# 16-bit transposes of the quantised weights and activations, with fewer and larger PSUM evacuations

A Trainium2 kernel in raw Bass, reviewed for correctness before it was run.

## The reference

~~~python
import numpy as np
import jax
import jax.numpy as jnp
def _softmax(x, axis=-1):
    return jax.nn.softmax(x, axis=axis)
def _gelu(x):
    return jax.nn.gelu(x, approximate=True)
def _silu(x):
    return jax.nn.silu(x)
def _sigmoid(x):
    return jax.nn.sigmoid(x)
def _layernorm(x, axis=-1, eps=1e-05):
    m = jnp.mean(x, axis=axis, keepdims=True)
    v = jnp.var(x, axis=axis, keepdims=True)
    return (x - m) / jnp.sqrt(v + eps)
def _scatter_add(tgt, idx, src, axis=0):
    return tgt.at[idx].add(src)
def _segment_sum(src, seg, n):
    return jax.ops.segment_sum(src, seg, n)
kernel_name = 'mk_xattn_ffn_d1_seqx_r8_8a0d96'
def setup_inputs(seed: int=0):
    np.random.seed(seed)
    _w = jnp.asarray
    def _rec_inputs():
        import jax
        import jax.numpy as jnp
        _rk = jax.random.key(seed)
        x = 7.22e-05 + 1 * jax.random.normal(jax.random.fold_in(_rk, 1), (16, 64, 256), jnp.float32)
        _lenS = 64 - jax.random.randint(jax.random.fold_in(_rk, 7), (16,), 0, max(1, 64 // 4) + 1, jnp.int32)
        _lenS2 = 64 - jax.random.randint(jax.random.fold_in(_rk, 8), (16,), 0, max(1, 64 // 4) + 1, jnp.int32)
        _ctx_2048P = jax.random.normal(jax.random.fold_in(_rk, 11), (16, 16, 256), jnp.float32)
        _ctx_2048c = jax.random.dirichlet(jax.random.fold_in(_rk, 511), 0.3 * jnp.ones((16,), jnp.float32), (16, 64))
        _ctx_2048t = jnp.einsum('bsk,bkd->bsd', _ctx_2048c, _ctx_2048P)
        _ctx_2048t = _ctx_2048t * jax.lax.rsqrt(jnp.mean(jnp.square(_ctx_2048t)) + 1e-12) * 0.953939
        ctx_2048 = 4.13588e-05 + 0.999923 * (_ctx_2048t + 0.3 * jax.random.normal(jax.random.fold_in(_rk, 611), (16, 64, 256), jnp.float32))
        return (x, ctx_2048)
    x, ctx_2048 = _rec_inputs()
    def _L0_xattn_setup():
        import jax, jax.numpy as jnp
        import numpy as np
        N_HEAD = 8
        key = jax.random.key(seed)
        k1, k2, k3 = jax.random.split(key, 3)
        B, D, L = (4, 128, 256)
        q = jax.random.normal(k1, (B, D, L), dtype=jnp.float32)
        k = jax.random.normal(k2, (B, D, L), dtype=jnp.float32)
        v = jax.random.normal(k3, (B, D, L), dtype=jnp.float32)
        gamma = jnp.ones((), dtype=jnp.float32)
        return {'q': q, 'k': k, 'v': v, 'gamma': gamma}
    _L0_xattn_all = _L0_xattn_setup()
    _L0_xattn_in = {k: v for k, v in _L0_xattn_all.items() if k in ('gamma',)}
    del _L0_xattn_all
    def _L0_ffn_setup():
        import jax, jax.numpy as jnp
        import numpy as np
        EPS = 1e-05
        RMS_EPS = 1e-06
        def activation_quant(x, num_bits=8):
            qn = -2 ** (num_bits - 1)
            qp = 2 ** (num_bits - 1) - 1
            xf = x.astype(jnp.float32)
            s = qp / jnp.clip(jnp.max(jnp.abs(xf), axis=-1, keepdims=True), EPS, None)
            return (jnp.clip(jnp.round(xf * s), qn, qp) / s).astype(x.dtype)
        def weight_quant(w):
            wf = w.astype(jnp.float32)
            s = 1.0 / jnp.clip(jnp.mean(jnp.abs(wf)), EPS, None)
            return (jnp.clip(jnp.round(wf * s), -1.0, 1.0) / s).astype(w.dtype)
        def bit_linear(x, w):
            qx = x + jax.lax.stop_gradient(activation_quant(x) - x)
            qw = w + jax.lax.stop_gradient(weight_quant(w) - w)
            return jnp.einsum('bsh,oh->bso', qx, qw)
        def rms_norm(x, weight, eps=RMS_EPS):
            xf = x.astype(jnp.float32)
            var = jnp.mean(xf * xf, axis=-1, keepdims=True)
            return weight * (xf * jax.lax.rsqrt(var + eps)).astype(x.dtype)
        key = jax.random.key(seed)
        k1, k2, k3, k4 = jax.random.split(key, 4)
        B, S, H, I = (2, 256, 256, 1024)
        scale = 1.0 / np.sqrt(H)
        return {'x': jax.random.normal(k1, (B, S, H), dtype=jnp.float32), 'w_gate': jax.random.normal(k2, (I, H), dtype=jnp.float32) * scale, 'w_up': jax.random.normal(k3, (I, H), dtype=jnp.float32) * scale, 'w_down': jax.random.normal(k4, (H, I), dtype=jnp.float32) * (1.0 / np.sqrt(I)), 'ln_weight': jnp.ones((I,), dtype=jnp.float32)}
    _L0_ffn_all = _L0_ffn_setup()
    _L0_ffn_in = {k: v for k, v in _L0_ffn_all.items() if k in ('w_gate', 'w_up', 'w_down', 'ln_weight')}
    del _L0_ffn_all
    return {'x': x, 'ctx_2048': ctx_2048, 'L0_xattn_gamma': _L0_xattn_in['gamma'], 'L0_ffn_w_gate': _L0_ffn_in['w_gate'], 'L0_ffn_w_up': _L0_ffn_in['w_up'], 'L0_ffn_w_down': _L0_ffn_in['w_down'], 'L0_ffn_ln_weight': _L0_ffn_in['ln_weight']}
def reference(x, ctx_2048, L0_xattn_gamma, L0_ffn_w_gate, L0_ffn_w_up, L0_ffn_w_down, L0_ffn_ln_weight):
    import jax
    import jax.numpy as jnp
    def _L0_xattn_ref(q, k, v, gamma):
        import jax, jax.numpy as jnp
        import numpy as np
        N_HEAD = 8
        B, Dq, Lq = q.shape
        Dv, Lk = (v.shape[-2], v.shape[-1])
        h = N_HEAD
        dq = Dq // h
        dv = Dv // h
        qh = q.reshape(B, h, dq, Lq)
        kh = k.reshape(B, h, dq, Lk)
        vh = v.reshape(B, h, dv, Lk)
        scale = 1.0 / jnp.sqrt(jnp.asarray(dq, dtype=q.dtype))
        qk = jnp.einsum('bhdq,bhdl->bhql', qh, kh) * scale
        sm = jax.nn.softmax(qk, axis=-1)
        ret = jnp.einsum('bhql,bhdl->bhdq', sm, vh)
        ret = ret.reshape(B, Dv, Lq)
        return gamma * ret
    def _L0_ffn_ref(x, w_gate, w_up, w_down, ln_weight):
        import jax, jax.numpy as jnp
        import numpy as np
        EPS = 1e-05
        RMS_EPS = 1e-06
        def activation_quant(x, num_bits=8):
            qn = -2 ** (num_bits - 1)
            qp = 2 ** (num_bits - 1) - 1
            xf = x.astype(jnp.float32)
            s = qp / jnp.clip(jnp.max(jnp.abs(xf), axis=-1, keepdims=True), EPS, None)
            return (jnp.clip(jnp.round(xf * s), qn, qp) / s).astype(x.dtype)
        def weight_quant(w):
            wf = w.astype(jnp.float32)
            s = 1.0 / jnp.clip(jnp.mean(jnp.abs(wf)), EPS, None)
            return (jnp.clip(jnp.round(wf * s), -1.0, 1.0) / s).astype(w.dtype)
        def bit_linear(x, w):
            qx = x + jax.lax.stop_gradient(activation_quant(x) - x)
            qw = w + jax.lax.stop_gradient(weight_quant(w) - w)
            return jnp.einsum('bsh,oh->bso', qx, qw)
        def rms_norm(x, weight, eps=RMS_EPS):
            xf = x.astype(jnp.float32)
            var = jnp.mean(xf * xf, axis=-1, keepdims=True)
            return weight * (xf * jax.lax.rsqrt(var + eps)).astype(x.dtype)
        h = jax.nn.silu(bit_linear(x, w_gate)) * bit_linear(x, w_up)
        h = rms_norm(h, ln_weight)
        return bit_linear(h, w_down)
    x = x + _L0_xattn_ref(_layernorm(x, axis=-1), ctx_2048, ctx_2048, L0_xattn_gamma)
    x = x + _L0_ffn_ref(_layernorm(x, axis=-1), L0_ffn_w_gate, L0_ffn_w_up, L0_ffn_w_down, L0_ffn_ln_weight)
    return x
_drawn_inputs = setup_inputs
def setup_inputs(seed=0):
    import zlib
    import numpy as np
    out = dict(_drawn_inputs(seed))
    spreads = {'L0_ffn_ln_weight': (1.0, 0.2)}
    factors = {}
    for name, (base, spread) in spreads.items():
        noise = np.random.default_rng([zlib.crc32(name.encode()), seed]).standard_normal(out[name].shape)
        drawn = base * np.exp(spread * noise) if base else spread * noise
        out[name] = jnp.asarray(drawn.astype(out[name].dtype))
    for name, factor in factors.items():
        out[name] = (out[name] * factor).astype(out[name].dtype)
    return out
~~~

## The kernel before

This version passed the check below.

Parts that the change does not touch are left out, as marked.

~~~python
from contextlib import ExitStack
import concourse.bass as bass
from concourse import mybir
ALU = mybir.AluOpType
ACT = mybir.ActivationFunctionType
AX = mybir.AxisListType
F32 = mybir.dt.float32
BF16 = mybir.dt.bfloat16
P = 128
B, D, L = 16, 64, 256
HEADS = 8
DH = D // HEADS
ROWS = B * D
T = ROWS // P
BH = P // DH
HALF = BH // 2
HID = 1024
PARTS = 3
REP = DH * PARTS
STACK = REP * PARTS
STACK_M = STACK + PARTS
A_BANKS = 3
MBUF = 4
QT, LT, KC = L // P, L // P, L // P
IC = HID // P
NBUF = 3
LAG = 14
RING = 8
GROUP = 4
SCALE = float(DH) ** -0.5
EPS = 1e-5
RMS_EPS = 1e-6
QP = 127.0
ROUND = 12582912.0
N_W = float(HID * L)
DMA = 16
PE_CTX, PE_M, PE_OTR, PE_RET, PE_ATR = 15, 21, 64, 70, 82
PE_G0, PE_G1, PE_HTR0, PE_HTR1, PE_DOWN = 86, 88, 105, 108, 113
ACT_CTX, ACT_M, ACT_O, ACT_AQ, ACT_AT = 16, 20, 62, 79, 82
ACT_T0, ACT_T1, ACT_SQ, ACT_HQ, ACT_H0, ACT_H1 = 86, 87, 93, 101, 107, 108
DVE_DEN, DVE_NORM, DVE_X1, DVE_LN, DVE_AGGR, DVE_XN, DVE_AMAX = 64, 66, 69, 69, 70, 73, 73
DVE_GU0, DVE_H0, DVE_GU1, DVE_H1, DVE_HMAX, DVE_OUT = 88, 88, 89, 90, 95, 113
POOL_M, POOL_RSTD = 21, 71
POOL_A, POOL_HW0, POOL_HW1, POOL_CR, POOL_H = 77, 97, 100, 100, 101
SP_LOAD, SP_OUT = -27, 119
QK_AT = (22, 38, 54, 70, 86, 102)
POOL_XHAT, ACT_QK1, POOL_QK1, ACT_QK2, POOL_QK3, SP_STORE = 0, 1, 5, 6, 9, 10
ACT_W = (22, 26, 30)
ACT_WS, WS_STEP, PE_W, DVE_W, POOL_WQ, DVE_WQ, WQ_STEP = 40, 4, 51, 51, 52, 54, 5
PE_WB, WB_STEP, WB_LAG = 56, 2, 0
BANK_CTX, BANK_M, BANK_OTR, BANK_RET, BANK_ATR, BANK_HTR0, BANK_HTR1, BANK_DOWN, BANK_W = 1, 1, 0, 0, 1, 0, 1, 0, 0
FIRST = -BH
PV_LAG = 2
PERIOD = 2 * BH
LAST = (PERIOD * (T - 1) + SP_OUT) // 2 + 2
N = BH * T
def tile_at(m, r):
    u, rest = divmod(m - r, PERIOD)
    return u if rest == 0 and 0 <= u < T else None
def split_at(m, r):
    return QK_AT.index(m - r) + 2 if m - r in QK_AT else None
def half_at(m, r):
    k, rest = divmod(m - r, PERIOD // 2)
    return k if rest == 0 and 0 <= k < 2 * T else None
def unit(n):
    t, i = divmod(n, BH)
    return t, i, HALF * (i // HALF) + 2 * (i % GROUP) + (i % HALF) // GROUP
def build(nc, x, ctx_in, gamma, w_gate, w_up, w_down, ln_weight, out):
    q_scratch = nc.dram_tensor("q_scratch", (T, DH, PARTS, BH, L), BF16, kind="Internal").ap()
    k_scratch = nc.dram_tensor("k_scratch", (T, DH, PARTS, BH, L), BF16, kind="Internal").ap()
# ... lines 71 to 73 left out
    with ExitStack() as ctx:
        def sb(name, shape, dt=F32):
            return ctx.enter_context(nc.sbuf_tensor(name, shape, dt))
        def ps(name):
            return ctx.enter_context(nc.psum_tensor(name, [P, 512], F32))
        def sem(name):
            return ctx.enter_context(nc.semaphore(name))
        x_sb = sb("x_sb", [P, T, L])
        c_sb = sb("c_sb", [P, T, L])
        w_sb = sb("w_sb", [P, 3, HID * L // P])
        lnw = sb("lnw", [P, HID])
        gam = sb("gam", [P, 1])
        ident = sb("ident", [P, P])
        ident_b = sb("ident_b", [P, P], BF16)
        ones = sb("ones", [P, P])
        neg_half = sb("neg_half", [P, T])
        minus_one = sb("minus_one", [P, 1])
        stats = sb("stats", [P, T, 6])
        mv = sb("mv", [P, T, 2])
        rstd = sb("rstd", [P, T])
        shift = sb("shift", [P, T - 2])
        xhat = sb("xhat", [P, 2, L])
        rest = sb("rest", [P, 2, 2, L])
        q_parts = sb("q_parts", [P, T, PARTS, L], BF16)
# ... lines 98 to 114 left out
        xn = sb("xn", [P, L])
        aq = sb("aq", [P, L])
        aT = sb("aT", [P, KC, P], BF16)
        a_max = sb("a_max", [P, 1])
        a_inv = sb("a_inv", [P, 1])
# ... lines 120 to 200 left out
        s_atr = sem("a_transposed")
        s_aT = sem("aT_ready")
        s_tsc = sem("tanh_scale")
        s_g = sem("gate_done")
# ... lines 205 to 213 left out
        s_ysc = sem("y_scale")
        s_hq = sem("h_rounded")
        s_htr = sem("h_transposed")
        s_hT = sem("hT_ready")
        s_hq_last = sem("h_rounded_dve")
        s_hT_last = sem("hT_ready_dve")
        s_y = sem("down_done")
        s_out = sem("out_made")
        s_st = [sem("out_stored0"), sem("out_stored1")]
        s_ws = sem("w_abs_sums")
        s_wt = sem("w_totals")
        s_wm = sem("w_means")
        s_wr = sem("w_rounded")
        s_wq = sem("w_limited")
        s_wtr = sem("w_transposed")
        s_wT = sem("wT_act")
        s_wTd = sem("wT_dve")
        s_dve = sem("dve_chain")
        s_pool = sem("pool_chain")
        block = ctx.enter_context(nc.Block())
        def gate_up(u, c):
            return (psA[0], psA[1]) if (u, c) == (T - 1, 1) else (psG, psU)
        WB = {PE_WB + WB_STEP * k: k for k in range(12)}
        def store(eng, t, k, c):
            src, dst = ((k_parts, k_scratch), (q_parts, q_scratch))[k]
            done = s_parts[t - 1] if t else (s_kst0[c], s_qst0)[k]
            eng.dma_start(dst[t, :, c].rearrange("d b l -> b d l"), src[:, t, c, :]).then_inc(done, DMA)
        def first_rest(eng, t, k):
            eng.wait_ge(s_p1, 2 * t + k + 1)
            eng.tensor_tensor(rest[:, t % 2, k, :], (c_sb[:, t, :], xhat[:, t % 2, :])[k],
                              (k_parts, q_parts)[k][:, t, 0, :], ALU.subtract).then_inc(s_r1, 1)
        def third_part(eng, t, k):
            eng.wait_ge(s_p2, 2 * t + k + 1)
            part = (k_parts, q_parts)[k]
            eng.tensor_tensor(part[:, t, 2, :], rest[:, t % 2, k, :], part[:, t, 1, :], ALU.subtract).then_inc(s_p3, 1)
        def weigh(eng, u, c):
            eng.wait_ge(s_h, 2 * u + c + 1)
            if u:
                eng.wait_ge(s_hq, u)
            else:
                eng.wait_ge(s_lnw, 2 * DMA)
            half = slice(c * 512, (c + 1) * 512)
            eng.tensor_tensor(hw[:, half], h[:, half], lnw[:, half], ALU.mult).then_inc(s_hw, 1)
        def load_k(eng, t, c, units, done):
            row = k_scratch[t, :, c, units].rearrange("d b l -> d (b l)")
            eng.dma_start(k_stack[REP * c:REP * (c + 1), t % NBUF, units].rearrange("p b l -> p (b l)"),
                          row.unsqueeze(1).to_broadcast([DH, PARTS, row.shape[1]])).then_inc(done, DMA)
        def load_q(eng, t, c, units, done):
            rows = q_scratch[t, :, :, units].rearrange("d c b l -> (d c) (b l)")
            eng.dma_start(q_stack[REP * c:REP * (c + 1), t % NBUF, units].rearrange("p b l -> p (b l)"),
                          rows).then_inc(done, DMA)
        def load_ones(eng):
            eng.wait_ge(s_rows, 1)
            eng.dma_start(k_stack[STACK:STACK_M].rearrange("p g b l -> p (g b) l"),
                          one_rows[:, :].unsqueeze(1).to_broadcast([PARTS, NBUF * BH, L])).then_inc(s_ones, DMA)
        @block.sync
        def _(sp):
            for t in range(2):
                sp.dma_start(c_sb[:, t, :], ctx_rows[t]).then_inc(s_c[t], DMA)
# ... lines 273 to 286 left out
            for m in range(2 * FIRST, 2 * LAST):
# ... lines 288 to 303 left out
                if k:
                    t, half = divmod(k, 2)
                    sp.wait_ge(s_mtsb, k + 1)
                    sp.dma_start(q_stack[STACK:STACK_M, t % NBUF, half * HALF:(half + 1) * HALF, :]
# ... lines 308 to 315 left out
        def _(pe):
            read = {}
            def take(bank, reader, count):
                if bank in read:
                    pe.wait_ge(*read[bank])
                read[bank] = (reader, count)
            def keep_clock(count):
                for _ in range(count):
                    pe.matmul(psB[0][:, :], aT[:, 0, :], wgT[:, 0, 0, 0:512], start=True, stop=True)
            pe.wait_ge(s_ident, 2)
            for m in range(2 * FIRST, 2 * LAST):
                n, after = divmod(m, 2)
                if not after and 0 <= n < N:
                    t, i, bh = unit(n)
                    if n == 0:
                        pe.wait_ge(s_first, 2 * PARTS * DMA)
                    if n == HALF or (t and i == 0):
                        pe.wait_ge(s_stack[t % NBUF], 2 * PARTS * DMA * (t // NBUF + 1))
                    if n >= A_BANKS:
                        pe.wait_ge(s_red, n - A_BANKS + 1)
                    for qt in range(QT):
                        mm = pe.matmul(psA[n % A_BANKS][:, qt * L:(qt + 1) * L],
                                       q_stack[0:STACK, t % NBUF, bh, qt * P:(qt + 1) * P],
                                       k_stack[0:STACK, t % NBUF, bh, :], start=True, stop=True)
                    mm.then_inc(s_a, 1)
                b = n - LAG
                if after and 0 <= b < N:
                    t, i, bh = unit(b)
                    if b == 0:
                        pe.wait_ge(s_mrow0, PARTS * DMA)
                    elif i == 0:
                        pe.wait_ge(s_mrow[0], DMA * t)
                    elif i == HALF:
                        pe.wait_ge(s_mrow[1], DMA * (t + 1))
                    if b == 0:
# ... lines 351 to 353 left out
                    for lt in range(LT):
                        mm = pe.matmul(psB[b % 2][:, lt * L:(lt + 1) * L],
                                       k_stack[:, t % NBUF, bh, lt * P:(lt + 1) * P],
                                       q_stack[:, t % NBUF, bh, :], start=True, stop=True)
                    mm.then_inc(s_b, 1)
                g = (n - LAG - PV_LAG) // GROUP
                if after and (n - LAG - PV_LAG) % GROUP == GROUP - 1 and 0 <= g < N // GROUP:
                    t, i = divmod(g, BH // GROUP)
                    half, par = divmod(i, 2)
                    pe.wait_ge(s_exp, GROUP * (g + 1))
                    if i == 0:
# ... lines 365 to 367 left out
                    for lt in range(LT):
                        for j in range(GROUP):
                            mm = pe.matmul(psO[32 * j:32 * (j + 1), half * L:(half + 1) * L],
                                           vt[:, t % 2, lt, half * GROUP + j, par, :],
                                           probs[:, (GROUP * g + j) % RING, lt * L:(lt + 1) * L],
                                           start=(par == 0 and lt == 0), stop=(par == 1 and lt == LT - 1))
                    mm.then_inc(s_pv, 1)
                t = tile_at(m, PE_CTX)
                if t is not None:
                    take(BANK_CTX, s_vt, 2 * (t + 1))
                    pe.wait_ge(s_c[min(t, 2)], DMA)
                    for lt in range(LT):
                        mm = pe.transpose(banks[BANK_CTX][:, lt * P:(lt + 1) * P], c_sb[:, t, lt * P:(lt + 1) * P], ident[:, :])
                    mm.then_inc(s_ctr, 1)
                k = half_at(m, PE_M)
                if k is not None:
                    take(BANK_M, s_mtsb, k + 1)
                    pe.wait_ge(s_ms, k + 1)
                    pe.transpose(banks[BANK_M][0:PARTS * HALF * QT, 0:P // 2].bitcast(BF16),
                                 m_parts[:, k % 2].rearrange("p c n -> p (c n)"), ident_b[:, :]).then_inc(s_mt, 1)
                if m == PE_W:
                    take(BANK_W, s_wm, 1)
                    pe.wait_ge(s_ws, 3)
                    pe.matmul(banks[BANK_W][:, 0:3], ones[:, :], wsum[:, :], start=True, stop=True).then_inc(s_wt, 1)
                if m in WB:
                    k = WB[m]
                    bank = banks[k % 2]
                    take(k % 2, (s_wT, s_wTd)[k % 2], k // 2 + 1)
                    w, r = divmod(k, 4)
                    pe.wait_ge(s_wq, w + 1)
                    for j in range(4):
                        if w < 2:
                            cc, kc = divmod(r, 2)
                            src = w_sb[:, w, (4 * cc + j) * L + kc * P:(4 * cc + j) * L + (kc + 1) * P]
                        else:
                            ic, hc = 2 * r + j // 2, j % 2
                            src = w_sb[:, w, hc * HID + ic * P:hc * HID + (ic + 1) * P]
                        mm = pe.transpose(bank[:, j * P:(j + 1) * P], src, ident[:, :])
                    mm.then_inc(s_wtr, 1)
                u = tile_at(m, PE_OTR)
                if u is not None:
                    take(BANK_OTR, s_on, 2 * (u + 1))
                    pe.wait_ge(s_oev, u + 1)
                    for k in range(4):
                        mm = pe.transpose(banks[BANK_OTR][:, k * P:(k + 1) * P], o_sb[:, k * P:(k + 1) * P], ident[:, :])
                    mm.then_inc(s_otr, 1)
                u = tile_at(m, PE_RET)
                if u is not None:
                    take(BANK_RET, s_x1, u + 1)
                    pe.wait_ge(s_on, 2 * (u + 1))
                    for qt in range(QT):
                        mm = pe.transpose(banks[BANK_RET][:, qt * P:(qt + 1) * P],
                                          on[:, qt].rearrange("p a b d -> p (a b d)"), ident[:, :])
                    mm.then_inc(s_ret, 1)
                u = tile_at(m, PE_ATR)
                if u is not None:
                    take(BANK_ATR, s_aT, u + 1)
                    pe.wait_ge(s_aq, u + 1)
                    for kc in range(KC):
                        mm = pe.transpose(banks[BANK_ATR][:, kc * P:(kc + 1) * P], aq[:, kc * P:(kc + 1) * P], ident[:, :])
                    mm.then_inc(s_atr, 1)
                for c, r in ((0, PE_G0), (1, PE_G1)):
                    u = tile_at(m, r)
                    if u is not None:
                        if c == 0:
                            pe.wait_ge(s_aT, u + 1)
                            pe.wait_ge(s_wT, 6)
                            pe.wait_ge(s_wTd, 6)
                        if (u, c) == (T - 1, 1):
                            pe.wait_ge(s_red, N)
                        for w, bank, done, reader in ((0, gate_up(u, c)[0], s_g, s_gu), (1, gate_up(u, c)[1], s_u, s_h)):
                            if (u, c) != (T - 1, 1):
                                take(w, reader, 2 * u + c + 1)
                            for kc in range(KC):
                                mm = pe.matmul(bank[:, :], aT[:, kc, :], wgT[:, w, kc, c * 512:(c + 1) * 512],
                                               start=(kc == 0), stop=(kc == KC - 1))
                            mm.then_inc(done, 1)
                        if (u, c) == (T - 1, 1):
                            keep_clock(4)
                            pe.wait_ge(s_h, 2 * T - 1)
                            keep_clock(4)
                            pe.wait_ge(s_h, 2 * T)
                            keep_clock(6)
                            pe.wait_ge(s_hmax, T)
                            keep_clock(2)
                for c, r in ((0, PE_HTR0), (1, PE_HTR1)):
                    u = tile_at(m, r)
                    if u is not None:
                        last = (u, c) == (T - 1, 0)
                        pe.wait_ge(*((s_hq, u + 1) if not last else (s_hq_last, 1)))
                        bank = banks[(BANK_HTR0, BANK_HTR1)[c]]
                        take((BANK_HTR0, BANK_HTR1)[c], *((s_hT, min(2 * u + c + 1, 2 * T - 1)) if not last else (s_hT_last, 1)))
                        for j in range(4):
                            ic = 4 * c + j
                            mm = pe.transpose(bank[:, j * P:(j + 1) * P], hq[:, ic * P:(ic + 1) * P], ident[:, :])
                        mm.then_inc(s_htr, 1)
                u = tile_at(m, PE_DOWN)
                if u is not None:
                    take(BANK_DOWN, s_out, u + 1)
                    for ic in range(IC):
                        if ic == 0 and u == T - 1:
                            pe.wait_ge(s_hT_last, 1)
                        elif ic % (IC // 2) == 0:
                            pe.wait_ge(s_hT, min(2 * u + ic // 4 + 1, 2 * T - 1))
                        mm = pe.matmul(banks[BANK_DOWN][:, 0:L], hT[:, ic, :], wdT[:, ic, :], start=(ic == 0), stop=(ic == IC - 1))
                    mm.then_inc(s_y, 1)
        @block.scalar
        def _(act):
            act.wait_ge(s_c[0], DMA)
            act.activation(k_parts[:, 0, 0, :], c_sb[:, 0, :], ACT.Copy).then_inc(s_p1, 1)
            act.wait_ge(s_p1, 1)
            store(act, 0, 0, 0)
            act.wait_ge(s_r1, 1)
# ... lines 481 to 506 left out
            for m in range(2 * FIRST, 2 * LAST):
                n, after = divmod(m, 2)
                b = n - LAG
                if after and 0 <= b < N:
                    act.wait_ge(s_b, b + 1)
                    if b >= RING:
# ... lines 513 to 525 left out
                if m in ACT_W:
                    k = ACT_W.index(m)
                    w = (w_gate, w_up, w_down)[k]
                    act.dma_start(w_sb[:, k, :].rearrange("p (c n) -> p c n", c=w.shape[0] // P),
                                  w.rearrange("(c p) n -> p c n", p=P)).then_inc(s_w[k], DMA)
                    if k == 2:
                        act.dma_start(lnw[:, :], ln_weight.partition_broadcast(P)).then_inc(s_lnw, DMA)
                        act.dma_start(gam[:, :], gamma.partition_broadcast(P)).then_inc(s_lnw, DMA)
                k, off = divmod(m - ACT_WS, WS_STEP)
                if off == 0 and 0 <= k < 3:
                    act.wait_ge(s_w[k], DMA)
                    act.activation(unused[:, :], w_sb[:, k, :], ACT.Abs,
                                   accum_out=wsum[:, k:k + 1]).then_inc(s_ws, 1)
                    act.wait_ge(s_ws, k + 1)
                k = half_at(m, ACT_M)
                if k is not None:
                    act.wait_ge(s_mt, k + 1)
                    if k == 2:
                        act.wait_ge(s_mrow0, PARTS * DMA)
                    elif k >= 3:
                        act.wait_ge(s_mrow[k % 2], DMA * ((k - 1) // 2))
                    act.activation(mt[:, k % 2, :], banks[BANK_M][0:PARTS * HALF * QT, 0:P // 2].bitcast(BF16),
                                   ACT.Copy).then_inc(s_mtsb, 1)
                    if k == 0:
                        act.wait_ge(s_mtsb, 1)
                        for c in range(PARTS):
                            rows = slice(c * HALF * QT, (c + 1) * HALF * QT)
                            act.dma_start(q_stack[STACK + c:STACK + c + 1, 0, 0:HALF, :]
                                          .rearrange("c b (q l) -> c (b q) l", q=QT), mt[rows, 0, :]).then_inc(s_mrow0, DMA)
                u = tile_at(m, ACT_O)
                if u is not None:
                    act.wait_ge(s_pv, (BH // GROUP) * (u + 1))
                    if u:
                        act.wait_ge(s_otr, u)
                    act.activation(o_sb[:, :], psO[:, :], ACT.Copy).then_inc(s_oev, 1)
                if m - WB_LAG in WB and WB[m - WB_LAG] % 2 == 0:
                    k = WB[m - WB_LAG]
                    act.wait_ge(s_wtr, k + 1)
                    w, r = divmod(k, 4)
                    cc, kc = divmod(r, 2)
                    dst = wgT[:, w, kc, 512 * cc:512 * (cc + 1)] if w < 2 else wdT[:, 2 * r:2 * r + 2, :].rearrange("p a b -> p (a b)")
                    act.activation(dst, psG[:, :], ACT.Identity, bias=-ROUND).then_inc(s_wT, 1)
                u = tile_at(m, ACT_AQ)
                if u is not None:
                    act.wait_ge(s_asig, u + 1)
                    if u:
                        act.wait_ge(s_atr, u)
                    act.activation(aq[:, :], xn[:, :], ACT.Identity, bias=ROUND, scale=a_sig[:, 0:1]).then_inc(s_aq, 1)
                u = tile_at(m, ACT_AT)
                if u is not None:
                    act.wait_ge(s_atr, u + 1)
                    if u:
                        act.wait_ge(s_u, 2 * u)
                    act.activation(aT[:, :, :].rearrange("p a b -> p (a b)"), banks[BANK_ATR][:, 0:KC * P], ACT.Identity,
                                   bias=-ROUND).then_inc(s_aT, 1)
                for c, r in ((0, ACT_T0), (1, ACT_T1)):
                    u = tile_at(m, r)
                    if u is not None:
                        act.wait_ge(s_g, 2 * u + c + 1)
                        act.wait_ge(s_tsc, u + 1)
                        if u:
                            act.wait_ge(s_gu, 2 * u + c - 1)
                        act.activation(th[:, c, :], gate_up(u, c)[0][:, :], ACT.Tanh, scale=tscale[:, 0:1]).then_inc(s_th, 1)
                u = tile_at(m, ACT_SQ)
                if u is not None:
                    if u:
                        act.wait_ge(s_cr, u)
                    if u < T - 1:
                        act.wait_ge(s_h, 2 * u + 2)
                        act.activation(unused[:, 0:HID], h[:, :], ACT.Square, accum_out=ssq[:, 0:1]).then_inc(s_ssq, 1)
                    else:
                        for c in range(2):
                            act.wait_ge(s_h, 2 * u + c + 1)
                            act.activation(unused[:, c * 512:(c + 1) * 512], h[:, c * 512:(c + 1) * 512], ACT.Square,
                                           accum_out=ssq[:, c:c + 1]).then_inc(s_ssq, 1)
                u = tile_at(m, ACT_HQ)
                if u is not None:
                    act.wait_ge(s_hsig, u + 1)
                    if u:
                        act.wait_ge(s_htr, 2 * u)
                    first = 0 if u < T - 1 else HID // 2
                    act.activation(hq[:, first:HID], hw[:, first:HID], ACT.Identity, bias=ROUND,
                                   scale=h_sig[:, 0:1]).then_inc(s_hq, 1)
                for c, r, bank in ((0, ACT_H0, banks[BANK_HTR0]), (1, ACT_H1, banks[BANK_HTR1])):
                    u = tile_at(m, r)
                    if u is not None and (u, c) != (T - 1, 0):
                        act.wait_ge(s_htr, 2 * u + c + 1)
                        if u:
                            act.wait_ge(s_y, u)
                        act.activation(hT[:, 4 * c:4 * c + 4, :].rearrange("p a b -> p (a b)"), bank[:, :],
                                       ACT.Identity, bias=-ROUND).then_inc(s_hT, 1)
                t = tile_at(m, ACT_CTX)
                if t is not None:
                    act.wait_ge(s_ctr, t + 1)
                    act.wait_ge(s_vt0, 4)
                    if t >= 2:
                        act.wait_ge(s_pv, (BH // GROUP) * (t - 1))
                    src = banks[BANK_CTX][:, 0:LT * P].rearrange("p (a b i d) -> p a b i d", a=LT, i=2, d=DH)
                    for i in range(2):
                        act.activation(vt[:, t % 2, :, :, i, 2 * DH * i:2 * DH * i + DH], src[:, :, :, i, :],
                                       ACT.Copy).then_inc(s_vt, 1)
        @block.vector
        def _(dve):
            links = [0]
            def link(ins):
                links[0] += 1
                ins.then_inc(s_dve, 1)
                dve.wait_ge(s_dve, links[0])
            for t in range(2):
# ... lines 635 to 639 left out
                dve.tensor_scalar(xhat[:, t, :], x_sb[:, t, :], mv[:, t, 0:1], rstd[:, t:t + 1],
                                  ALU.subtract, ALU.mult).then_inc(s_xhat, 1)
                third_part(dve, t, 0)
                dve.wait_ge(s_xhat, t + 1)
                first_rest(dve, t, 1)
                third_part(dve, t, 1)
            for m in range(2 * FIRST, 2 * LAST):
                n, after = divmod(m, 2)
                if m == 2 * FIRST:
                    dve.wait_ge(s_x[2], DMA)
# ... lines 650 to 654 left out
                    st.then_inc(s_xvar, 1)
                if after and 0 <= n < N:
                    k = n // HALF
                    if n % HALF == 0 and k >= MBUF:
                        dve.wait_ge(s_ms, k - MBUF + 1)
                    bh = unit(n)[2]
# ... lines 661 to 664 left out
                if m == DVE_W:
                    dve.wait_ge(s_wt, 1)
                    link(dve.tensor_scalar(wmean[:, :], banks[BANK_W][:, 0:3], 1.0 / N_W, EPS, ALU.mult, ALU.max))
                    link(dve.reciprocal(winv[:, :], wmean[:, :]))
                    dve.tensor_scalar(whalf[:, :], wmean[:, 0:1], 0.5, None, ALU.mult).then_inc(s_wm, 1)
                k, off = divmod(m - DVE_WQ, WQ_STEP)
                if off == 0 and 0 <= k < 3:
                    dve.wait_ge(s_wr, k + 1)
                    dve.tensor_scalar(w_sb[:, k, :], w_sb[:, k, :], ROUND - 1.0, ROUND + 1.0, ALU.max,
                                      ALU.min).then_inc(s_wq, 1)
                if m - WB_LAG in WB and WB[m - WB_LAG] % 2 == 1:
                    k = WB[m - WB_LAG]
                    w, r = divmod(k, 4)
                    cc, kc = divmod(r, 2)
                    dst = wgT[:, w, kc, 512 * cc:512 * (cc + 1)] if w < 2 else wdT[:, 2 * r:2 * r + 2, :].rearrange("p a b -> p (a b)")
                    dve.wait_ge(s_wtr, k + 1)
                    dve.tensor_scalar(dst, psU[:, :], ROUND, None, ALU.subtract).then_inc(s_wTd, 1)
                u = tile_at(m, DVE_DEN)
                if u is not None:
                    dve.wait_ge(s_otr, u + 1)
                    o = banks[BANK_OTR][:, :].rearrange("p (a q b d) -> p a q b d", a=2, q=QT, d=2 * DH)
                    if u:
                        dve.wait_ge(s_on, 2 * u)
                    dve.reciprocal(rden[:, :, :, :], o[:, :, :, :, DH]).then_inc(s_den, 1)
                u = tile_at(m, DVE_NORM)
                if u is not None:
                    dve.wait_ge(s_den, u + 1)
                    if u:
                        dve.wait_ge(s_ret, u)
                    o = banks[BANK_OTR][:, :].rearrange("p (a q b d) -> p a q b d", a=2, q=QT, d=2 * DH)
                    for a in range(2):
                        dve.tensor_tensor(on[:, :, a], o[:, a, :, :, 0:DH],
# ... lines 697 to 699 left out
                if u is not None:
                    dve.wait_ge(s_ret, u + 1)
                    if u == 0:
                        dve.wait_ge(s_lnw, 2 * DMA)
                    dve.scalar_tensor_tensor(out=x1[:, u % 2, :], in0=banks[BANK_RET][:, 0:L], scalar=gam[:, 0:1],
                                             in1=x_sb[:, u, :], op0=ALU.mult, op1=ALU.add).then_inc(s_x1, 1)
                u = tile_at(m, DVE_LN)
# ... lines 707 to 718 left out
                if u is not None:
                    dve.wait_ge(s_rstd2, u + 1)
                    if u:
                        dve.wait_ge(s_aq, u)
                    dve.tensor_scalar(xn[:, :], x1[:, u % 2, :], mv2[:, 0:1], rstd2[:, 0:1], ALU.subtract,
                                      ALU.mult).then_inc(s_xn, 1)
                u = tile_at(m, DVE_AMAX)
# ... lines 726 to 753 left out
                if u is not None:
# ... lines 755 to 760 left out
                    if u == T - 1:
                        dve.wait_ge(s_hmax, u + 1)
                        dve.wait_ge(s_cr, u + 1)
                        link(dve.tensor_scalar(h_inv[:, :], h_max[:, :], cr127[:, 0:1], EPS / QP, ALU.mult, ALU.max))
                        link(dve.reciprocal(h_rec[:, :], h_inv[:, :]))
                        dve.wait_ge(s_hq, u)
                        dve.wait_ge(s_out, u)
                        dve.tensor_tensor(h_sig[:, :], h_rec[:, :], cr[:, :], ALU.mult).then_inc(s_hsig, 1)
                        dve.tensor_tensor(yscale[:, :], h_inv[:, :], wmean[:, 2:3], ALU.mult).then_inc(s_ysc, 1)
                        dve.wait_ge(s_hsig, u + 1)
                        dve.wait_ge(s_htr, 2 * u)
                        dve.tensor_scalar(hq[:, 0:HID // 2], hw[:, 0:HID // 2], h_sig[:, 0:1], ROUND, ALU.mult,
                                          ALU.add).then_inc(s_hq_last, 1)
                        dve.wait_ge(s_htr, 2 * T - 1)
                        dve.wait_ge(s_y, u)
                        dve.tensor_scalar(hT[:, 0:IC // 2, :].rearrange("p a b -> p (a b)"), banks[BANK_HTR0][:, :],
                                          ROUND, None, ALU.subtract).then_inc(s_hT_last, 1)
                u = tile_at(m, DVE_OUT)
                if u is not None:
                    dve.wait_ge(s_y, u + 1)
                    dve.wait_ge(s_ysc, u + 1)
                    if u >= 2:
                        dve.wait_ge(s_st[u % 2], DMA * (u // 2))
                    dve.scalar_tensor_tensor(out=y_sb[:, u % 2, :], in0=banks[BANK_DOWN][:, 0:L], scalar=yscale[:, 0:1],
                                             in1=x1[:, u % 2, :], op0=ALU.mult, op1=ALU.add).then_inc(s_out, 1)
        @block.gpsimd
        def _(pool):
            links = [0]
            def link(ins):
                links[0] += 1
                ins.then_inc(s_pool, 1)
                pool.wait_ge(s_pool, links[0])
            pool.memset(neg_half[:, :], -0.5).then_inc(s_const, 1)
            pool.memset(minus_one[:, :], -1.0).then_inc(s_const, 1)
            link(pool.memset(ident[:, :], 0.0))
            pool.affine_select(out=ident[:, :], in_=ident[:, :], compare_op=ALU.not_equal, fill=1.0, base=0,
                               pattern=[[-1, P]], channel_multiplier=1).then_inc(s_ident, 1)
            pool.wait_ge(s_ident, 1)
            pool.tensor_copy(ident_b[:, :], ident[:, :]).then_inc(s_ident, 1)
            pool.memset(one_rows[:, :], 1.0).then_inc(s_rows, 1)
            pool.memset(ones[:, :], 1.0).then_inc(s_const, 1)
            pool.wait_ge(s_const, 3)
            for t in range(2):
                pool.wait_ge(s_xvar, t + 1)
                link(pool.tensor_scalar(rstd[:, t:t + 1], mv[:, t, 1:2], 1.0, EPS, ALU.mult, ALU.add))
                pool.tensor_tensor(rstd[:, t:t + 1], rstd[:, t:t + 1], neg_half[:, t:t + 1], ALU.pow).then_inc(s_rstd, 1)
            link(pool.memset(vt[:, :, :, :, :, :], 0.0))
            for i in range(2):
                for b in range(2):
# ... lines 810 to 815 left out
            for m in range(2 * FIRST, 2 * LAST):
                n, after = divmod(m, 2)
                t = split_at(m, POOL_XHAT)
                if t is not None:
# ... lines 820 to 829 left out
                if t is not None:
                    for k in range(2):
                        pool.wait_ge(s_p3, 2 * t + k - 3)
                        first_rest(pool, t, k)
                k, off = divmod(m - POOL_WQ, WQ_STEP)
                if off == 0 and 0 <= k < 3:
                    if k == 0:
                        pool.wait_ge(s_wm, 1)
                    pool.tensor_scalar(w_sb[:, k, :], w_sb[:, k, :], winv[:, k:k + 1], ROUND, ALU.mult,
                                       ALU.add).then_inc(s_wr, 1)
                k = half_at(m, POOL_M)
                if k is not None:
# ... lines 842 to 847 left out
                    link(pool.tensor_copy(part[:, 1, :], mrest[:, :]))
                    pool.tensor_tensor(part[:, 2, :], mrest[:, :], part[:, 1, :], ALU.subtract).then_inc(s_ms, 1)
                u = tile_at(m, POOL_RSTD)
                if u is not None:
# ... lines 852 to 890 left out
                if u is not None and u < T - 1:
# ... lines 892 to 895 left out
                    if u:
                        pool.wait_ge(s_hq, u)
                        pool.wait_ge(s_out, u)
                    pool.tensor_tensor(h_sig[:, :], h_rec[:, :], cr[:, :], ALU.mult).then_inc(s_hsig, 1)
                    pool.tensor_tensor(yscale[:, :], h_inv[:, :], wmean[:, 2:3], ALU.mult).then_inc(s_ysc, 1)
_INS = ["x", "ctx_2048", "L0_xattn_gamma", "L0_ffn_w_gate", "L0_ffn_w_up", "L0_ffn_w_down", "L0_ffn_ln_weight"]
def kernel(**inputs):
# ... lines 903 to 908 left out
    for name in _INS:
        a = _np.ascontiguousarray(inputs[name])
        arrays[f"in_{name}_dram"] = a
        args.append(nc.dram_tensor(f"in_{name}_dram", a.shape, _mybir.dt.from_np(a.dtype), kind="ExternalInput").ap())
    args.append(nc.dram_tensor("out_0_dram", (B, D, L), F32, kind="ExternalOutput").ap())
# ... lines 914 to 917 left out
~~~

## The change

The quantised operands are rounded by adding a large fp32 constant. That constant now carries 0x6600 in its low half, so the low 16 bits of each rounded word are the fp16 number 1536 + n. TensorE transposes only those halves, as stride-2 fp16 operands against an fp16 identity. A 2 KiB bank therefore holds eight 128×128 blocks in place of four, and the evacuation subtracts 1536 to give exact bf16 integers. The weight transposes fall from twelve batches to six, and all tiles except the last transpose and evacuate `hq` in one batch.

~~~diff
--- before.py
+++ after.py
@@ -5,8 +5,9 @@
 ACT = mybir.ActivationFunctionType
 AX = mybir.AxisListType
 F32 = mybir.dt.float32
 BF16 = mybir.dt.bfloat16
+F16 = mybir.dt.float16
 P = 128
 B, D, L = 16, 64, 256
 HEADS = 8
 DH = D // HEADS
@@ -30,9 +31,10 @@
 SCALE = float(DH) ** -0.5
 EPS = 1e-5
 RMS_EPS = 1e-6
 QP = 127.0
-ROUND = 12582912.0
+HALF_LOW = 1536.0
+ROUND = 12582912.0 + 0x6600
 N_W = float(HID * L)
 DMA = 16
 PE_CTX, PE_M, PE_OTR, PE_RET, PE_ATR = 15, 21, 64, 70, 82
 PE_G0, PE_G1, PE_HTR0, PE_HTR1, PE_DOWN = 86, 88, 105, 108, 113
@@ -46,9 +48,9 @@
 QK_AT = (22, 38, 54, 70, 86, 102)
 POOL_XHAT, ACT_QK1, POOL_QK1, ACT_QK2, POOL_QK3, SP_STORE = 0, 1, 5, 6, 9, 10
 ACT_W = (22, 26, 30)
 ACT_WS, WS_STEP, PE_W, DVE_W, POOL_WQ, DVE_WQ, WQ_STEP = 40, 4, 51, 51, 52, 54, 5
-PE_WB, WB_STEP, WB_LAG = 56, 2, 0
+PE_WB, WB_STEP, WB_LAG = 56, 3, 0
 BANK_CTX, BANK_M, BANK_OTR, BANK_RET, BANK_ATR, BANK_HTR0, BANK_HTR1, BANK_DOWN, BANK_W = 1, 1, 0, 0, 1, 0, 1, 0, 0
 FIRST = -BH
 PV_LAG = 2
 PERIOD = 2 * BH
@@ -84,8 +86,9 @@
         lnw = sb("lnw", [P, HID])
         gam = sb("gam", [P, 1])
         ident = sb("ident", [P, P])
         ident_b = sb("ident_b", [P, P], BF16)
+        ident_h = sb("ident_h", [P, P], F16)
         ones = sb("ones", [P, P])
         neg_half = sb("neg_half", [P, T])
         minus_one = sb("minus_one", [P, 1])
         stats = sb("stats", [P, T, 6])
@@ -230,11 +233,21 @@
         s_wTd = sem("wT_dve")
         s_dve = sem("dve_chain")
         s_pool = sem("pool_chain")
         block = ctx.enter_context(nc.Block())
+        def low(rows):
+            return rows.bitcast(F16)[:, 0::2]
+        def half_bank(bank):
+            return bank[:, :].bitcast(F16)
         def gate_up(u, c):
             return (psA[0], psA[1]) if (u, c) == (T - 1, 1) else (psG, psU)
-        WB = {PE_WB + WB_STEP * k: k for k in range(12)}
+        def w_rows(k):
+            w, r = divmod(k, 2)
+            src = half_bank(banks[k % 2])
+            if w < 2:
+                return wgT[:, w, :, 512 * r:512 * (r + 1)], src.rearrange("p (a b) -> p a b", a=KC)
+            return wdT[:, 4 * r:4 * r + 4, :].rearrange("p a b -> p (a b)"), src
+        WB = {PE_WB + WB_STEP * k: k for k in range(6)}
         def store(eng, t, k, c):
             src, dst = ((k_parts, k_scratch), (q_parts, q_scratch))[k]
             done = s_parts[t - 1] if t else (s_kst0[c], s_qst0)[k]
             eng.dma_start(dst[t, :, c].rearrange("d b l -> b d l"), src[:, t, c, :]).then_inc(done, DMA)
@@ -321,9 +334,9 @@
                 read[bank] = (reader, count)
             def keep_clock(count):
                 for _ in range(count):
                     pe.matmul(psB[0][:, :], aT[:, 0, :], wgT[:, 0, 0, 0:512], start=True, stop=True)
-            pe.wait_ge(s_ident, 2)
+            pe.wait_ge(s_ident, 3)
             for m in range(2 * FIRST, 2 * LAST):
                 n, after = divmod(m, 2)
                 if not after and 0 <= n < N:
                     t, i, bh = unit(n)
@@ -390,20 +403,20 @@
                     pe.wait_ge(s_ws, 3)
                     pe.matmul(banks[BANK_W][:, 0:3], ones[:, :], wsum[:, :], start=True, stop=True).then_inc(s_wt, 1)
                 if m in WB:
                     k = WB[m]
-                    bank = banks[k % 2]
+                    bank = half_bank(banks[k % 2])
                     take(k % 2, (s_wT, s_wTd)[k % 2], k // 2 + 1)
-                    w, r = divmod(k, 4)
+                    w, r = divmod(k, 2)
                     pe.wait_ge(s_wq, w + 1)
-                    for j in range(4):
+                    for j in range(8):
                         if w < 2:
-                            cc, kc = divmod(r, 2)
-                            src = w_sb[:, w, (4 * cc + j) * L + kc * P:(4 * cc + j) * L + (kc + 1) * P]
+                            kc, row = divmod(j, 4)
+                            at = (4 * r + row) * L + kc * P
                         else:
-                            ic, hc = 2 * r + j // 2, j % 2
-                            src = w_sb[:, w, hc * HID + ic * P:hc * HID + (ic + 1) * P]
-                        mm = pe.transpose(bank[:, j * P:(j + 1) * P], src, ident[:, :])
+                            ic, hc = 4 * r + j // 2, j % 2
+                            at = hc * HID + ic * P
+                        mm = pe.transpose(bank[:, j * P:(j + 1) * P], low(w_sb[:, w, at:at + P]), ident_h[:, :])
                     mm.then_inc(s_wtr, 1)
                 u = tile_at(m, PE_OTR)
                 if u is not None:
                     take(BANK_OTR, s_on, 2 * (u + 1))
@@ -423,17 +436,17 @@
                 if u is not None:
                     take(BANK_ATR, s_aT, u + 1)
                     pe.wait_ge(s_aq, u + 1)
                     for kc in range(KC):
-                        mm = pe.transpose(banks[BANK_ATR][:, kc * P:(kc + 1) * P], aq[:, kc * P:(kc + 1) * P], ident[:, :])
+                        mm = pe.transpose(half_bank(banks[BANK_ATR])[:, kc * P:(kc + 1) * P], low(aq[:, kc * P:(kc + 1) * P]), ident_h[:, :])
                     mm.then_inc(s_atr, 1)
                 for c, r in ((0, PE_G0), (1, PE_G1)):
                     u = tile_at(m, r)
                     if u is not None:
                         if c == 0:
                             pe.wait_ge(s_aT, u + 1)
-                            pe.wait_ge(s_wT, 6)
-                            pe.wait_ge(s_wTd, 6)
+                            pe.wait_ge(s_wT, 3)
+                            pe.wait_ge(s_wTd, 3)
                         if (u, c) == (T - 1, 1):
                             pe.wait_ge(s_red, N)
                         for w, bank, done, reader in ((0, gate_up(u, c)[0], s_g, s_gu), (1, gate_up(u, c)[1], s_u, s_h)):
                             if (u, c) != (T - 1, 1):
@@ -449,27 +462,33 @@
                             pe.wait_ge(s_h, 2 * T)
                             keep_clock(6)
                             pe.wait_ge(s_hmax, T)
                             keep_clock(2)
+                u = tile_at(m, PE_HTR0)
+                if u is not None and u < T - 1:
+                    pe.wait_ge(s_hq, u + 1)
+                    take(BANK_HTR0, s_hT, u + 1)
+                    for ic in range(IC):
+                        mm = pe.transpose(half_bank(banks[BANK_HTR0])[:, ic * P:(ic + 1) * P],
+                                          low(hq[:, ic * P:(ic + 1) * P]), ident_h[:, :])
+                    mm.then_inc(s_htr, 1)
                 for c, r in ((0, PE_HTR0), (1, PE_HTR1)):
-                    u = tile_at(m, r)
-                    if u is not None:
-                        last = (u, c) == (T - 1, 0)
-                        pe.wait_ge(*((s_hq, u + 1) if not last else (s_hq_last, 1)))
-                        bank = banks[(BANK_HTR0, BANK_HTR1)[c]]
-                        take((BANK_HTR0, BANK_HTR1)[c], *((s_hT, min(2 * u + c + 1, 2 * T - 1)) if not last else (s_hT_last, 1)))
+                    if tile_at(m, r) == T - 1:
+                        pe.wait_ge((s_hq_last, s_hq)[c], (1, T)[c])
+                        take((BANK_HTR0, BANK_HTR1)[c], (s_hT_last, s_hT)[c], (1, T)[c])
                         for j in range(4):
                             ic = 4 * c + j
-                            mm = pe.transpose(bank[:, j * P:(j + 1) * P], hq[:, ic * P:(ic + 1) * P], ident[:, :])
+                            mm = pe.transpose(half_bank(banks[(BANK_HTR0, BANK_HTR1)[c]])[:, j * P:(j + 1) * P],
+                                              low(hq[:, ic * P:(ic + 1) * P]), ident_h[:, :])
                         mm.then_inc(s_htr, 1)
                 u = tile_at(m, PE_DOWN)
                 if u is not None:
                     take(BANK_DOWN, s_out, u + 1)
                     for ic in range(IC):
                         if ic == 0 and u == T - 1:
                             pe.wait_ge(s_hT_last, 1)
-                        elif ic % (IC // 2) == 0:
-                            pe.wait_ge(s_hT, min(2 * u + ic // 4 + 1, 2 * T - 1))
+                        elif ic == (0 if u < T - 1 else IC // 2):
+                            pe.wait_ge(s_hT, u + 1)
                         mm = pe.matmul(banks[BANK_DOWN][:, 0:L], hT[:, ic, :], wdT[:, ic, :], start=(ic == 0), stop=(ic == IC - 1))
                     mm.then_inc(s_y, 1)
         @block.scalar
         def _(act):
@@ -560,12 +579,10 @@
                     act.activation(o_sb[:, :], psO[:, :], ACT.Copy).then_inc(s_oev, 1)
                 if m - WB_LAG in WB and WB[m - WB_LAG] % 2 == 0:
                     k = WB[m - WB_LAG]
                     act.wait_ge(s_wtr, k + 1)
-                    w, r = divmod(k, 4)
-                    cc, kc = divmod(r, 2)
-                    dst = wgT[:, w, kc, 512 * cc:512 * (cc + 1)] if w < 2 else wdT[:, 2 * r:2 * r + 2, :].rearrange("p a b -> p (a b)")
-                    act.activation(dst, psG[:, :], ACT.Identity, bias=-ROUND).then_inc(s_wT, 1)
+                    dst, src = w_rows(k)
+                    act.activation(dst, src, ACT.Identity, bias=-HALF_LOW).then_inc(s_wT, 1)
                 u = tile_at(m, ACT_AQ)
                 if u is not None:
                     act.wait_ge(s_asig, u + 1)
                     if u:
@@ -575,10 +592,10 @@
                 if u is not None:
                     act.wait_ge(s_atr, u + 1)
                     if u:
                         act.wait_ge(s_u, 2 * u)
-                    act.activation(aT[:, :, :].rearrange("p a b -> p (a b)"), banks[BANK_ATR][:, 0:KC * P], ACT.Identity,
-                                   bias=-ROUND).then_inc(s_aT, 1)
+                    act.activation(aT[:, :, :].rearrange("p a b -> p (a b)"), half_bank(banks[BANK_ATR])[:, 0:KC * P], ACT.Identity,
+                                   bias=-HALF_LOW).then_inc(s_aT, 1)
                 for c, r in ((0, ACT_T0), (1, ACT_T1)):
                     u = tile_at(m, r)
                     if u is not None:
                         act.wait_ge(s_g, 2 * u + c + 1)
@@ -601,20 +618,24 @@
                 u = tile_at(m, ACT_HQ)
                 if u is not None:
                     act.wait_ge(s_hsig, u + 1)
                     if u:
-                        act.wait_ge(s_htr, 2 * u)
+                        act.wait_ge(s_htr, u)
                     first = 0 if u < T - 1 else HID // 2
                     act.activation(hq[:, first:HID], hw[:, first:HID], ACT.Identity, bias=ROUND,
                                    scale=h_sig[:, 0:1]).then_inc(s_hq, 1)
-                for c, r, bank in ((0, ACT_H0, banks[BANK_HTR0]), (1, ACT_H1, banks[BANK_HTR1])):
-                    u = tile_at(m, r)
-                    if u is not None and (u, c) != (T - 1, 0):
-                        act.wait_ge(s_htr, 2 * u + c + 1)
-                        if u:
-                            act.wait_ge(s_y, u)
-                        act.activation(hT[:, 4 * c:4 * c + 4, :].rearrange("p a b -> p (a b)"), bank[:, :],
-                                       ACT.Identity, bias=-ROUND).then_inc(s_hT, 1)
+                u = tile_at(m, ACT_H0)
+                if u is not None and u < T - 1:
+                    act.wait_ge(s_htr, u + 1)
+                    if u:
+                        act.wait_ge(s_y, u)
+                    act.activation(hT[:, :, :].rearrange("p a b -> p (a b)"), half_bank(banks[BANK_HTR0]),
+                                   ACT.Identity, bias=-HALF_LOW).then_inc(s_hT, 1)
+                if tile_at(m, ACT_H1) == T - 1:
+                    act.wait_ge(s_htr, T + 1)
+                    act.wait_ge(s_y, T - 1)
+                    act.activation(hT[:, IC // 2:IC, :].rearrange("p a b -> p (a b)"),
+                                   half_bank(banks[BANK_HTR1])[:, 0:HID // 2], ACT.Identity, bias=-HALF_LOW).then_inc(s_hT, 1)
                 t = tile_at(m, ACT_CTX)
                 if t is not None:
                     act.wait_ge(s_ctr, t + 1)
                     act.wait_ge(s_vt0, 4)
@@ -673,13 +694,11 @@
                     dve.tensor_scalar(w_sb[:, k, :], w_sb[:, k, :], ROUND - 1.0, ROUND + 1.0, ALU.max,
                                       ALU.min).then_inc(s_wq, 1)
                 if m - WB_LAG in WB and WB[m - WB_LAG] % 2 == 1:
                     k = WB[m - WB_LAG]
-                    w, r = divmod(k, 4)
-                    cc, kc = divmod(r, 2)
-                    dst = wgT[:, w, kc, 512 * cc:512 * (cc + 1)] if w < 2 else wdT[:, 2 * r:2 * r + 2, :].rearrange("p a b -> p (a b)")
                     dve.wait_ge(s_wtr, k + 1)
-                    dve.tensor_scalar(dst, psU[:, :], ROUND, None, ALU.subtract).then_inc(s_wTd, 1)
+                    dst, src = w_rows(k)
+                    dve.tensor_scalar(dst, src, HALF_LOW, None, ALU.subtract).then_inc(s_wTd, 1)
                 u = tile_at(m, DVE_DEN)
                 if u is not None:
                     dve.wait_ge(s_otr, u + 1)
                     o = banks[BANK_OTR][:, :].rearrange("p (a q b d) -> p a q b d", a=2, q=QT, d=2 * DH)
@@ -767,15 +786,15 @@
                         dve.wait_ge(s_out, u)
                         dve.tensor_tensor(h_sig[:, :], h_rec[:, :], cr[:, :], ALU.mult).then_inc(s_hsig, 1)
                         dve.tensor_tensor(yscale[:, :], h_inv[:, :], wmean[:, 2:3], ALU.mult).then_inc(s_ysc, 1)
                         dve.wait_ge(s_hsig, u + 1)
-                        dve.wait_ge(s_htr, 2 * u)
+                        dve.wait_ge(s_htr, u)
                         dve.tensor_scalar(hq[:, 0:HID // 2], hw[:, 0:HID // 2], h_sig[:, 0:1], ROUND, ALU.mult,
                                           ALU.add).then_inc(s_hq_last, 1)
-                        dve.wait_ge(s_htr, 2 * T - 1)
+                        dve.wait_ge(s_htr, T)
                         dve.wait_ge(s_y, u)
-                        dve.tensor_scalar(hT[:, 0:IC // 2, :].rearrange("p a b -> p (a b)"), banks[BANK_HTR0][:, :],
-                                          ROUND, None, ALU.subtract).then_inc(s_hT_last, 1)
+                        dve.tensor_scalar(hT[:, 0:IC // 2, :].rearrange("p a b -> p (a b)"), half_bank(banks[BANK_HTR0])[:, 0:HID // 2],
+                                          HALF_LOW, None, ALU.subtract).then_inc(s_hT_last, 1)
                 u = tile_at(m, DVE_OUT)
                 if u is not None:
                     dve.wait_ge(s_y, u + 1)
                     dve.wait_ge(s_ysc, u + 1)
@@ -796,8 +815,9 @@
             pool.affine_select(out=ident[:, :], in_=ident[:, :], compare_op=ALU.not_equal, fill=1.0, base=0,
                                pattern=[[-1, P]], channel_multiplier=1).then_inc(s_ident, 1)
             pool.wait_ge(s_ident, 1)
             pool.tensor_copy(ident_b[:, :], ident[:, :]).then_inc(s_ident, 1)
+            pool.tensor_copy(ident_h[:, :], ident[:, :]).then_inc(s_ident, 1)
             pool.memset(one_rows[:, :], 1.0).then_inc(s_rows, 1)
             pool.memset(ones[:, :], 1.0).then_inc(s_const, 1)
             pool.wait_ge(s_const, 3)
             for t in range(2):
~~~

## The check

The check is the build for the chip, then a run in the instruction-level simulator with its race detector on. The run must end, and the outputs must be finite and agree with the reference within bounds. The ways it can end:

A. it passes
B. a data race: two accesses to the same memory (SBUF, PSUM or DRAM) that nothing orders, a PSUM bank conflict among them
C. a semaphore race: a wait that different increments can meet, or an increment or clear that is not ordered with a wait and can change what the wait sees
D. deadlock or hang: instructions wait on each other for ever, whether the build finds the cycle, the simulator stops, or the run times out
E. NaN or inf turns up in an output or on the way
F. wrong values: finite, but they differ from the reference by more than the check allows
G. a read of memory that was never written or still holds another tile's data, or an access out of bounds
H. the build refuses the kernel: no space, an operand or instruction that the hardware rules do not allow, or a check of the builder such as low-precision accumulation
I. the chip stops the program with an error

## The review, before the run

**Numerics.** `ROUND` is 12582912 + 26112 = 12609024. It is even and below 2^24, so ulp is 1 and ties round as before. Its bits are 0x4B406600. As fp16, 0x6600 is 1.5·2^10 = 1536, with spacing 1 from 0x6400 to 0x67FF. For n in [-127, 127] the low half runs 0x6581 to 0x667F, with no borrow and no change of exponent. Clamped weights give 0x65FF to 0x6601, which is 1535 to 1537. The transpose against an fp16 identity is exact, subtracting 1536 is exact, and bf16 holds the result exactly.

**Layout.** `rows.bitcast(F16)[:, 0::2]` takes the low half on a little-endian layout.
- Gate and up: `at = (4 * r + row) * L + kc * P` lands at bank column kc·512 + row·128. `w_rows` reads it as `(a b)` with a=KC into `wgT[:, w, :, 512r:512(r+1)]`. This matches.
- Down: j maps to (ic−4r)·256 + hc·128, which matches `wdT[:, 4r:4r+4, :]`.
- Eight blocks of 256 bytes fill exactly one bank. The `aq` transpose writes and reads 256 halves. The last tile uses 512 halves in each bank. No unwritten half is read.

**PSUM rules.** The Trainium skill's PSUM page says a 2-byte transpose writes aligned pairs and never accumulates. Every output here has unit step, even length and a 4-byte start. Later matmul groups in these banks begin with `start=True`. Reading fp16 from PSUM on ScalarE or VectorE is legal, and the `BANK_M` path already does this with bf16.

**Weight batches, m = 56, 59, 62, 65, 68, 71.**
- `s_wtr` reaches 6. `s_wT` and `s_wTd` reach 3 each, and the gate waits now say 3.
- `s_wq` is incremented at DVE m = 54, 59, 64. PE needs 1 at 56, 2 at 62 and 3 at 68.
- Bank 0: k=0 waits on `s_wm`. k=2 at 62 is followed by OTR at 64, which waits `s_wT` 2. k=4 at 68 waits `s_on` 2, and RET at 70 waits `s_wT` 3.
- Bank 1: k=1 waits `s_mtsb` 3, and k=3 waits `s_wTd` 1. The M transpose at 69 waits `s_wTd` 2. k=5 waits `s_mtsb` 4, and CTX at 79 waits `s_wTd` 3.

**Deadlock suspects.**
- ACT at m=62 runs `ACT_O` first, needing `s_pv` 4 from PE m=63. PE reaches 63 with only `s_wT` 1 and earlier exps, so there is no cycle.
- ACT at m=68 first waits `s_mt` 4 from PE m=69. PE 69 needs DVE's m=65 evacuation and Pool's `s_ms`, not ACT 68. PE 70 then waits on ACT 68. This closes cleanly.
- DVE at 64 waits for OTR, and at 69 it waits for RET. Neither PE step needs a later DVE step.

**h path, T=8.**
- `s_htr` gets one increment for each of tiles 0–6 and two for tile 7, total 9. Reuse of `hq` waits for u. DVE's last evacuation waits for 8, and ACT's waits for 9 through `T + 1`.
- `s_hT` totals 8. The down projection waits u+1 at ic 0, or `s_hT_last` and then 8 at ic 4 for the last tile.
- Writes to `hT` still wait on `s_y`. ACT and DVE write disjoint halves in the last tile.
- Bank 0 goes HTR0 (105), DOWN (113), G0 (118), each ordered by `take`. Dropping HTR1 for early tiles only removes uses of bank 1.

**Identity.** `s_ident` gets three increments, in order on Pool, and PE waits for 3. `ident_h` costs 256 bytes per partition.

**Least trust.** The builder must accept the stride-2 fp16 view as a transpose input, and the float bias `-HALF_LOW`. The old code already passed `bias=-ROUND` with no matching constant tensor in the Pool prologue, and a step of 2 is well inside operand limits. Waits on renumbered semaphores in omitted lines are the other unknown. Every consumer these semaphores logically need is visible and updated.

Chances: A 0.88, B 0.015, C 0.01, D 0.02, E 0.005, F 0.025, G 0.01, H 0.03, I 0.005.

Forecast: A.

## The result

The version passed the check. It also gave the right result on a Trainium2 chip.

## Which parts matter

Each of these was run through the same check:

- the change without its part at lines 453 to 567 (from `for c, r in ((0, PE_HTR0), (1, PE_HTR1)):`) of the kernel before: failed with a data race ("RaceCondition: Single-core race (core 0) / WRITE(wgT) without proper synchronization with prior op WRITE(wgT) which is DVE instruction #62, but this WRITE is only synchronized with DVE instructions through #61. / Prior Instruction I-2814 : DVE TensorScalarPtr wait:S[w_transposed]>=2 out=[dt.bfloat16@wgT_set+512:[[4096, 128], [1024, 2], [1, 512]]] in=[dt.float16@psU_set:[[1024, 128], [1, 1024]], 1536] op0=AluOpType.subtract reverse0=False op1=AluOpType.bypass reverse1=False apply_transpose=False is_tensor_scalar_addr=False is_scalar_tensor_tensor=False is")
- the change without its part at lines 579 to 616 (from `act.activation(aT[:, :, :].rearrange("p a b -> p (a b)"), banks[BANK_A`) of the kernel before: produced NaN or inf ("NonfiniteError: h has 65019 nonfinite elements, 49.605560302734375%")
- the change without its part at lines 677 to 800 (from `w, r = divmod(k, 4)`) of the kernel before: deadlocked ("DeadlockException: Deadlock detected! / simulate(): machine quiescent with 21 timeline(s) still parked — deadlock: /   core 0 I-1943: parked on SemWait { wait: SyncWait { sync_type: semaphore, id: 148, ant_name: Some("ctx_transposed"), wait_mode: sem_ge_imm, wait_value: Some(1), wait_reg: None }, receive_overhead_ns: 4 }")

## Why

**The two weight evacuators stay on disjoint columns.** `w_rows` takes `w, r = divmod(k, 2)`. ACT handles even k (r=0) and DVE handles odd k (r=1).
- For `wgT`, ACT always writes columns 0:512 and DVE always writes 512:1024, over both `KC` blocks. `wdT` is split into blocks 0:4 and 4:8 in the same way.
- Nothing orders ACT's k=2 write after DVE's k=1 write. PE's batch k=2 takes bank 0 behind `s_wT`, and its wait for `s_wq` 2 is met by the DVE limiting step just before the k=1 evacuation, not by that evacuation.

The first left-out run restores ACT's old indexing, and it decides this point. At k=2, `divmod(2, 4)` gives w=0, r=2, and `divmod(2, 2)` gives cc=1, kc=0. ACT would then write `wgT[:, 0, 0, 512:1024]`.

The reported DVE instruction waits `S[w_transposed]>=2`, which is k=1. It writes `wgT_set+512:[[4096, 128], [1024, 2], [1, 512]]`, which covers those bytes. The printed text names only the DVE side; the ACT side is counted here.

**Every reader takes the bank at the writer's width.** The ATR step now writes 256 fp16 elements, 512 bytes per partition. Its reader uses `half_bank(banks[BANK_ATR])[:, 0:KC * P]` with `bias=-HALF_LOW`.

The second left-out run restores the fp32 reader, and it gave "h has 65019 nonfinite elements". Two neighbours such as 0x6600 0x6600, read as one fp32 word, are about 1.5e23. Gate times up can then pass the fp32 range, which fits the message.

That part also restores `act.wait_ge(s_htr, 2 * u + c + 1)` in the old `hT` loop. With one `s_htr` increment per early tile, the wait at u=0, c=1 would need 2 while PE's second HTR waits for an `hq` that ACT writes only later. The run stopped at the nonfinite values, so this hang is not run.

**The third identity is counted.** In code order, PE's `pe.wait_ge(s_ident, 3)` stands before its loop, PE's context transpose comes at m=15, and ACT's `act.wait_ge(s_ctr, t + 1)` comes at m=16.

The third left-out range reaches over the new Pool line `pool.tensor_copy(ident_h[:, :], ident[:, :]).then_inc(s_ident, 1)`. Without it `s_ident` stops at 2. PE never enters its loop, and ACT waits for PE. The printed waiter, `ctx_transposed` at value 1, fits ACT at t=0. PE's own parked wait is not in the excerpt.

**The numbers are exact.** `ROUND` is 12609024, bits 0x4B406600. It is even and in the binade where fp32 steps by 1, so rounding to nearest even is as before. For n in [-127, 127] the low half stays in 0x6581 to 0x667F, which is fp16 1536+n with step 1. A transpose moves these values exactly, and subtracting 1536 leaves integers that bf16 holds. An odd offset would have moved the ties (not run).

**The layout matches.** For gate and up, bank column kc·512 + row·128 meets `(a b)` with `a=KC`. For down, column (ic−4r)·256 + hc·128 meets `wdT[:, 4 * r:4 * r + 4, :]`.

**The counts match.**
- `s_wtr` reaches 6, and `s_wT` and `s_wTd` reach 3 each, as the gate step waits.
- `s_htr` reaches 9: one for each of tiles 0 to 6 and two for tile 7. DVE waits for `T` and ACT for `T + 1`.
- `s_hT` reaches 8, and the down step waits `u + 1`.

**Not settled.** Each left-out part covers several edits, and each run shows only its first failure. The `WB_STEP` change from 2 to 3 was not run alone. No run isolates the `ROUND` constant.

## On a chip

This version also gave the right result on a Trainium2 chip, so the stride-2 fp16 operands and the packed bank held there on that run. A simulator pass alone would leave open how the chip places 2-byte transpose output. The Trainium skill's page "PSUM — Partial Sum Buffer" says such a transpose writes aligned pairs and overwrites, and the unit-step, even-length outputs in the code suit that.

## The review in hindsight

The forecast was right. The deciding steps were the bit pattern 0x4B406600, the column maps of `w_rows`, and the full count of `s_wtr`, `s_wT`, `s_wTd`, `s_htr` and `s_hT` against their waits. The review also followed bank 0 and bank 1 through m = 56 to 71, which closed the deadlock suspects.

There is one real gap. The layout check asks whether each batch lands in the right columns of `wgT` and `wdT`. It never says that ACT's and DVE's writes there are disjoint, though it says so for `hT` in the last tile. Nothing orders ACT's k=2 write after DVE's k=1 write, so only disjointness keeps them apart, and the first left-out run failed exactly there. `divmod(k, 2)` with ACT on even k and DVE on odd k shows it in one step.

The closing sentence "Every consumer these semaphores logically need is visible and updated" goes further than the printed code allows, since the review had just named omitted lines as an unknown. The pass bears it out.

The identity count was checked, and the third left-out run is consistent with its importance.

## What to carry to other kernels

When batches are regrouped and two engines evacuate alternate ones, list what each engine writes to the shared destination and check that the sets are disjoint; old indexing on one side alone produced a write-write race here. When a PSUM bank's element type changes, change every reader's view and bias with the writer, since an fp32 read of packed fp16 pairs gave nonfinite values. When a constant or a batch is added or merged, recount the semaphore's increments against every wait. For 2-byte transposes into PSUM, keep the output at unit step, with even runs on 4-byte starts, which the Trainium skill's page "PSUM — Partial Sum Buffer" gives as the case where each element lands at its own address.
